# A change to a kernel

A Trainium2 kernel in raw Bass. Each change is traced through the code before it is run; then its result is given, and at the end why.

## The kernel

This version passes the check below. Lines that stand in the diff are not repeated here, as marked.

~~~python
import concourse.bass as bass
from concourse import mybir
from contextlib import ExitStack
def fsmn_ternary_layer(nc, x_in, W1_in, b1_in, W2_in, b2_in, mw_in, w_in, alpha_in, bias_in,
                       ident_in, tapsum_in, out):
    f32 = mybir.dt.float32
    f32r = mybir.dt.float32r
    ALU = mybir.AluOpType
    ACT = mybir.ActivationFunctionType
    AX = mybir.AxisListType
    B, S, D = x_in.shape
    TAPS = mw_in.shape[0] - 1
    P = 128
    KH = D // P
    TILES = B * S // P
    CH = 4
    N = CH * P
    CHUNKS = TILES // CH
    CPB = CHUNKS // B
    L = 32
    Q = P // L
    NB = S // L
    LAGS = (TAPS + L - 2) // L + 1
    LEAD = LAGS - 1
    G = KH * L
    GS = 4
    SLOTS = 4
    USES = G // GS // SLOTS
    RUN = LAGS * L
    WROW = P
# ... lines 31 to 36 stand in the diff
    taps_dram = nc.dram_tensor("padded_taps", [Q, G, WROW], f32, kind="Internal")
    ctx = ExitStack()
    with ctx:
        def sb(name, shape, dt=f32):
            return ctx.enter_context(nc.sbuf_tensor(name, shape, dt))
        def sem(name):
            return ctx.enter_context(nc.semaphore(name))
        x = sb("x", [P, TILES, D])
        p = sb("p", [P, G, B, LEAD + NB])
        runs = sb("runs", [P, G, RUN])
        T = [sb(f"T{s}", [P, GS, LAGS, Q, L]) for s in range(SLOTS)]
        y = sb("y", [P, G, B * NB])
        yT0 = p[:, 0:L, :, :].rearrange("p g b n -> p (g b n)")[:, 0:B * S]
        yT1 = [sb(f"yT1_{j}", [P, N]) for j in range(2)]
        xn = [sb(f"xn{j}", [P, CH, D]) for j in range(2)]
        hi = [[sb(f"hi{j}{h}", [P, N], f32r) for h in range(KH)] for j in range(2)]
        lo = [[sb(f"lo{j}{h}", [P, N], f32r) for h in range(KH)] for j in range(2)]
        ffn = [sb(f"ffn{u}", [P, 2 * D]) for u in range(2)]
        stats = [sb(f"stats{j}", [P, CH, 6]) for j in range(2)]
        meanvar = [sb(f"meanvar{j}", [P, CH, 2]) for j in range(2)]
        var = [sb(f"var{j}", [P, CH]) for j in range(2)]
        std = [sb(f"std{j}", [P, CH]) for j in range(2)]
        rinv = [sb(f"rinv{j}", [P, CH]) for j in range(2)]
        newt = [sb(f"newt{j}", [P, CH]) for j in range(2)]
        newt2 = [sb(f"newt2{j}", [P, CH]) for j in range(2)]
        rstd = [sb(f"rstd{j}", [P, CH]) for j in range(2)]
        shift = [sb(f"shift{j}", [P, CH]) for j in range(2)]
        ident = sb("ident", [P, P])
        ones = sb("ones", [P, P])
        tapsum = sb("tapsum", [TAPS + 2, C_ALL])
        mw = sb("mw", [TAPS + 2, D])
        W1 = sb("W1", [P, KH, D])
        W2 = sb("W2", [P, KH, D])
        W1h, W1l = sb("W1h", [P, KH, D], f32r), sb("W1l", [P, KH, D], f32r)
        W2h, W2l = sb("W2h", [P, KH, D], f32r), sb("W2l", [P, KH, D], f32r)
        w, tern = (ffn[u][:, :].rearrange("p (h d) -> p h d", h=KH) for u in range(2))
        wneg = yT1[0][:, :].rearrange("p (h d) -> p h d", h=KH)
        wabs = sb("wabs", [P, 1])
        warm = sb("warm", [P, 1])
        wT = sb("wT", [P, KH, D], f32r)
        delta = sb("delta", [P, 2])
        alpha = sb("alpha", [P, 1])
        biases = sb("biases", [P, 2, D])
        taps = sb("taps", [P, KH, C_ALL])
        wpad = sb("wpad", [P, KH, WROW])
        xsums = sb("xsums", [P, KH, CHUNKS])
        xsum = sb("xsum", [P, KH, B])
        total = sb("total", [P, KH, B])
        b1sum = sb("b1sum", [P, KH])
        const = sb("const", [P, KH, B])
        constT = sb("constT", [P, KH, B, P])
        tail = sb("tail", [P, KH, TAPS])
        biasrow = sb("biasrow", [P, D])
        rows = sb("rows", [P, B, D])
        edge = sb("edge", [TAPS, D])
        def bank(name):
            return ctx.enter_context(nc.psum_tensor(name, [P, N], f32))
        xT_ps = [bank(f"xT_ps{h}") for h in range(KH)]
# ... lines 95 to 102 stand in the diff
        taps_mm, taps_done, wpad_done, taps_stored = sem("taps_mm"), sem("taps_done"), sem("wpad_done"), sem("taps_stored")
        wabs_done, wsum_mm, delta_done, ndelta_done = sem("wabs_done"), sem("wsum_mm"), sem("delta_done"), sem("ndelta_done")
        wneg_done, tern_done, wT_mm, wT_done = sem("wneg_done"), sem("tern_done"), sem("wT_mm"), sem("wT_done")
        W1h_done, W1l_done, W2h_done, W2l_done = sem("W1h_done"), sem("W1l_done"), sem("W2h_done"), sem("W2l_done")
        runs_loaded = sem("runs_loaded")
        T_built = [sem(f"T_built{s}") for s in range(SLOTS)]
# ... lines 109 to 114 stand in the diff
        pT_mm = [sem(f"pT_mm{h}") for h in range(KH)]
        p_done = [sem(f"p_done{h}") for h in range(KH)]
        o_mm = [sem(f"o_mm{u}") for u in range(2)]
        o_taken = [sem(f"o_taken{u}") for u in range(2)]
        ffn_added = [sem(f"ffn_added{u}") for u in range(2)]
        xsum_done, total_mm, const_a, const_done = sem("xsum_done"), sem("total_mm"), sem("const_a"), sem("const_done")
        constT_done, tail_done, rows_mm, edge_mm = sem("constT_done"), sem("tail_done"), sem("rows_mm"), sem("edge_mm")
        biasrow_done, rows_done, edge_done, rows_added, edge_added = (
            sem("biasrow_done"), sem("rows_done"), sem("edge_done"), sem("rows_added"), sem("edge_added"))
        y_mm = [sem(f"y_mm{u}") for u in range(2)]
        y_done = [sem(f"y_done{u}") for u in range(2)]
        yT0_done, yT1_done = sem("yT0_done"), sem("yT1_done")
        yhi_done = [sem(f"yhi_done{h}") for h in range(KH)]
        ylo_done = [sem(f"ylo_done{h}") for h in range(KH)]
        out_done = [sem(f"out_done{u}") for u in range(2)]
# ... lines 130 to 135 stand in the diff
            engine.tensor_copy(T[s][rows_q, :, :, q, :],
                               runs[rows_q, ds(use * (SLOTS * GS) + s * GS, GS), :].rearrange("p g (l j) -> p g l j", j=L)
                               ).then_inc(T_built[s], 1)
        @block.sync
# ... lines 140 to 154 stand in the diff
                sp.dma_start(taps_dram[q, :, :].rearrange("(h r) x -> r h x", h=KH),
                             wpad[q * L:(q + 1) * L, :, :]).then_inc(taps_stored, 16)
            for k in range(CHUNKS // 2, CHUNKS // 2 + 2):
                load_x(k)
            sp.wait_ge(taps_stored, 16 * Q)
            for q in range(Q):
                sp.dma_start(runs[q * L:(q + 1) * L, :, :],
                             bass.AP(tensor=taps_dram, offset=q * G * WROW, ap=[[1, L], [WROW, G], [1, RUN]])
                             ).then_inc(runs_loaded, 16)
# ... lines 164 to 175 stand in the diff
            nc.gpsimd.memset(wpad[:, :, :], 0.0).then_inc(zeroed, 1)
# ... lines 177 to 200 stand in the diff
            pool.wait_ge(rows_added, 2 * CHUNKS)
            for b in range(B):
                at = x[0:TAPS, b * CPB * CH, :]
                if b:
                    pool.wait_ge(edge_added, b)
                nc.gpsimd.tensor_tensor(at, at, edge[:, :], ALU.add).then_inc(edge_added, 1)
            pool.wait_ge(edge_added, B)
            def y_low(k, j):
# ... lines 209 to 229 stand in the diff
                    act.wait_ge(xT_mm[h], k + 1)
                    if reused and h == 0:
                        act.wait_ge(o_mm[1], k - 1)
                    nc.scalar.activation(hi[j][h][:, :], xT_ps[h][:, :], ACT.Copy,
                                         accum_out=xsums[:, h, ds(k, 1)]).then_inc(hi_done[h], 1)
            def take_ffn(k):
                for u in range(2):
                    act.wait_ge(o_mm[u], k + 1)
                    act.wait_ge(ffn_added[u], k)
                    nc.scalar.activation(ffn[u][:, :], o_ps[u][:, :], ACT.Copy,
# ... lines 240 to 250 stand in the diff
            normalise(1, 1, False)
            act.wait_ge(wT_mm, 1)
            nc.scalar.activation(wT[:, :, :], y_ps[1][:, :].rearrange("p (h o) -> p h o", h=KH),
                                 ACT.Copy).then_inc(wT_done, 1)
# ... lines 255 to 261 stand in the diff
                    normalise(k + 2, j, True)
                take_ffn(k)
            for j in range(2):
                first_phase(j, j)
            with act.Fori(1, CHUNKS // 2 - 1) as i:
# ... lines 267 to 273 stand in the diff
                act.wait_ge(y_mm[s % 2], i * (SLOTS // 2) + s // 2 + 1)
                nc.scalar.activation(y[:, ds(i * (SLOTS * GS) + s * GS, GS), :],
                                     y_ps[s % 2][:, :].rearrange("p (g n) -> p g n", g=GS),
                                     ACT.Copy).then_inc(y_done[s % 2], 1)
            def y_high_first(k, j):
                act.wait_ge(o_mm[1], k + CHUNKS - 1)
                act.wait_ge(yT0_done, k + 1)
                nc.scalar.activation(hi[j][0][:, :], yT0[:, ds(k * N, N)], ACT.Copy).then_inc(yhi_done[0], 1)
            def y_high_second(k, j):
                act.wait_ge(yT1_done, k + 1)
                nc.scalar.activation(hi[j][1][:, :], yT1[j][:, :], ACT.Copy).then_inc(yhi_done[1], 1)
            with act.Fori(0, USES - 1) as i:
                for s in range(SLOTS):
# ... lines 287 to 297 stand in the diff
                    y_high_second(2 * i + j, j)
# ... lines 299 to 332 stand in the diff
                V.tensor_tensor(lo[j][h][:, :], xT_ps[h][:, :], hi[j][h][:, :].bitcast(f32),
                                ALU.subtract).then_inc(lo_done[h], 1)
            def to_filter_layout(k, h):
                dve.wait_ge(pT_mm[h], k + 1)
# ... lines 337 to 356 stand in the diff
            dve.wait_ge(taps_mm, 1)
            V.tensor_copy(wpad[:, :, L - 1:L - 1 + TAPS],
                          y_ps[0][:, 0:KH * C_ALL].rearrange("p (h c) -> p h c", h=KH)[:, :, 0:TAPS]).then_inc(wpad_done, 1)
            V.tensor_copy(taps[:, :, :], y_ps[0][:, 0:KH * C_ALL].rearrange("p (h c) -> p h c", h=KH)).then_inc(taps_done, 1)
            dve.wait_ge(wsum_mm, 1)
            V.tensor_scalar(delta[:, 0:1], y_ps[1][:, 0:1], THRESH, None, ALU.mult).then_inc(delta_done, 1)
            V.tensor_scalar(delta[:, 1:2], y_ps[1][:, 0:1], -THRESH, None, ALU.mult).then_inc(ndelta_done, 1)
            dve.wait_ge(ndelta_done, 1)
            V.tensor_scalar(wneg, w, delta[:, 1:2], None, ALU.is_lt).then_inc(wneg_done, 1)
            dve.wait_ge(wneg_done, 1)
            V.scalar_tensor_tensor(tern, w, delta[:, 0:1], wneg, ALU.is_gt, ALU.subtract).then_inc(tern_done, 1)
            def first_phase(k, j, more=2):
                if more >= 2:
# ... lines 370 to 382 stand in the diff
            for k in range(CHUNKS - 2):
                first_phase(k, k % 2)
            dve.wait_ge(runs_loaded, 16 * Q)
            dve.wait_ge(zeroed, 3 + SLOTS)
            def build_slot(s, i):
                for q in range(Q):
                    build_T(V, s, q, i)
            build_slot(0, 0)
            first_phase(CHUNKS - 2, 0, more=1)
            build_slot(1, 0)
            V.tensor_reduce(xsum[:, :, :], xsums[:, :, :].rearrange("p h (b k) -> p h b k", b=B),
                            axis=AX.X, op=ALU.add).then_inc(xsum_done, 1)
            first_phase(CHUNKS - 1, 1, more=0)
            V.tensor_tensor(b1sum[:, :], taps[:, :, C_B1], taps[:, :, C_SUM], ALU.mult).then_inc(const_a, 1)
            for h in range(KH):
                last = V.tensor_scalar(tail[:, h, :], taps[:, h, C_TAIL:C_TAIL + TAPS], taps[:, h, C_B1:C_B1 + 1], None, ALU.mult)
            last.then_inc(tail_done, 1)
            dve.wait_ge(total_mm, 1)
            for h in range(KH):
                V.scalar_tensor_tensor(total[:, h, :], taps[:, h, C_B1:C_B1 + 1].to_broadcast([P, B]), float(S),
                                       xT_ps[0][:, B * h:B * h + B], ALU.mult, ALU.add).then_inc(const_a, 1)
            dve.wait_ge(const_a, 1 + KH)
            for h in range(KH):
                V.tensor_scalar(const[:, h, :], total[:, h, :], taps[:, h, C_MW0:C_MW0 + 1], b1sum[:, h:h + 1],
                                ALU.mult, ALU.add).then_inc(const_done, 1)
            dve.wait_ge(const_done, KH)
            V.tensor_copy(constT[:, :, :, :], const[:, :, :].unsqueeze(3).to_broadcast([P, KH, B, P])).then_inc(constT_done, 1)
            dve.wait_ge(rows_mm, 1)
            dve.wait_ge(biasrow_done, 1)
            for b in range(B):
                last = V.tensor_tensor(rows[:, b, :], xT_ps[1][:, b * D:(b + 1) * D], biasrow[:, :], ALU.add)
            last.then_inc(rows_done, 1)
            dve.wait_ge(edge_mm, 1)
            V.tensor_copy(edge[:, :], pT_ps[0][0:TAPS, 0:D]).then_inc(edge_done, 1)
            def from_filter_layout(dst, k, h):
                src = y[:, h * L:(h + 1) * L, ds(k * (N // L), N // L)].rearrange("p r n -> p n r")
                return V.transpose(dst.rearrange("p (n i) -> p n i", i=L), src)
            for s in range(2, SLOTS):
                build_slot(s, 0)
            def rebuild_slot(i, s):
                dve.wait_ge(y_mm[s % 2], (i - 1) * (SLOTS // 2) + s // 2 + 1)
                build_slot(s, i)
            assert USES // KH + 1 == USES - 1
            with dve.Fori(1, USES - 1) as i:
                for s in range(SLOTS):
                    rebuild_slot(i, s)
            dve.wait_ge(W2h_done, 1)
            V.tensor_tensor(W2l[:, :, :], W2[:, :, :], W2h[:, :, :].bitcast(f32), ALU.subtract).then_inc(W2l_done, 1)
            for u in range(2):
                dve.wait_ge(y_done[u], G // GS // KH // 2)
            for s in range(SLOTS):
                rebuild_slot(USES - 1, s)
                for k in range(s * CHUNKS // SLOTS, (s + 1) * CHUNKS // SLOTS):
                    from_filter_layout(yT0[:, ds(k * N, N)], k, 0).then_inc(yT0_done, 1)
            for u in range(2):
                dve.wait_ge(y_done[u], G // GS // 2)
            def y_transposed(k, j):
                if k >= 2:
                    dve.wait_ge(ylo_done[1], k - 1)
                from_filter_layout(yT1[j][:, :], k, 1).then_inc(yT1_done, 1)
            def y_low(k, j):
                dve.wait_ge(yhi_done[1], k + 1)
                V.tensor_tensor(lo[j][1][:, :], yT1[j][:, :], hi[j][1][:, :].bitcast(f32),
                                ALU.subtract).then_inc(ylo_done[1], 1)
            def finish(k, u):
                dve.wait_ge(o_mm[u], k + CHUNKS + 1)
                at = x[:, chunk_tiles(k, 2 * u, 2), :]
                V.tensor_tensor(at, out_ps[k % 2][u][:, :].rearrange("p (t c) -> p t c", t=2), at,
                                ALU.add).then_inc(out_done[u], 1)
            for k in range(2):
                y_transposed(k, k)
                y_low(k, k)
# ... lines 455 to 472 stand in the diff
                        last = nc.tensor.transpose(xT_ps[h][:, t * P:(t + 1) * P], xn[j][:, t, h * P:(h + 1) * P], ident[:, :])
                    last.then_inc(xT_mm[h], 1)
            def project(k, j):
                for h in range(KH):
                    pe.wait_ge(p_done[h], k)
                    hs = slice(h * P, (h + 1) * P)
                    for d in range(KH):
                        if h == 0:
                            pe.wait_ge(hi_done[d], k + 1)
                        mm(pT_ps[h][:, :], W1h[:, d, hs], hi[j][d][:, :], start=(d == 0), stop=False)
                        mm(pT_ps[h][:, :], W1l[:, d, hs], hi[j][d][:, :], start=False, stop=False)
                    for d in range(KH):
                        if h == 0:
# ... lines 486 to 493 stand in the diff
                        for d in range(KH):
                            mm(o_ps[u][:, t * D:(t + 1) * D], hi[j][d][:, cols], wT[:, d, :], start=(d == 0), stop=False)
# ... lines 496 to 504 stand in the diff
            for h in range(KH):
                last = mm(y_ps[0][:, h * C_ALL:(h + 1) * C_ALL], mw[:, h * P:(h + 1) * P], tapsum[:, :], start=True, stop=True)
# ... lines 507 to 516 stand in the diff
            pe.wait_ge(tern_done, 1)
            for d in range(KH):
# ... lines 519 to 532 stand in the diff
                    last = mm(xT_ps[0][:, B * h:B * h + B], W1[:, d, h * P:(h + 1) * P], xsum[:, d, :],
                              start=(d == 0), stop=(d == KH - 1))
            last.then_inc(total_mm, 1)
            def filter_slot(i, s):
                pe.wait_ge(T_built[s], Q * (i + 1))
                pe.wait_ge(y_done[s % 2], i * (SLOTS // 2) + s // 2)
                for g in range(GS):
                    for lag in range(LAGS):
                        moving = p[:, ds(i * (SLOTS * GS) + s * GS + g, 1), :, LEAD - lag:LEAD - lag + NB]
                        last = mm(y_ps[s % 2][:, g * B * NB:(g + 1) * B * NB], T[s][:, g, lag, :, :].rearrange("p q j -> p (q j)"),
                                  moving.rearrange("p g b n -> p (g b) n"), start=(lag == 0), stop=(lag == LAGS - 1))
                last.then_inc(y_mm[s % 2], 1)
            for h in range(KH):
                pe.wait_ge(p_done[h], CHUNKS)
            pe.wait_ge(zeroed, 3 + SLOTS)
            filter_slot(0, 0)
            pe.wait_ge(W2_loaded, 16)
            pe.wait_ge(constT_done, 1)
            pe.wait_ge(tail_done, 1)
            for b in range(B):
                for h in range(KH):
                    last = mm(xT_ps[1][:, b * D:(b + 1) * D], constT[:, h, b, :], W2[:, h, :], start=(h == 0), stop=(h == KH - 1))
            last.then_inc(rows_mm, 1)
            for h in range(KH):
                last = mm(pT_ps[0][0:TAPS, 0:D], tail[:, h, :], W2[:, h, :], start=(h == 0), stop=(h == KH - 1))
            last.then_inc(edge_mm, 1)
            for s in range(1, SLOTS):
                filter_slot(0, s)
# ... lines 561 to 571 stand in the diff
                    for u in range(2):
                        if h == 0 and reused:
# ... lines 574 to 592 stand in the diff
    import numpy as np
    m = np.zeros((taps + 2, 2 * taps + 3), np.float32)
    for d in range(taps):
        m[1 + d, d] = 1
        m[0, d] = -1
        m[1 + d, taps:taps + d] = -1
        m[0, taps + d] = taps - 1 - d
    m[1:taps + 1, 2 * taps] = 1
    m[0, 2 * taps] = -taps
    m[0, 2 * taps + 1] = 1
    m[taps + 1, 2 * taps + 2] = 1
    return {"ident": np.eye(128, dtype=np.float32), "tapsum": m}
def kernel(**inputs):
    import numpy as np
    import concourse.bacc as bacc
    from concourse.bass_utils import run_bass_kernel_spmd
    nc = bacc.Bacc("TRN2", target_bir_lowering=False, num_devices=1)
    arrays, args = {}, []
    consts = _constants(inputs["L0_attn_memory_weights"].shape[0] - 1)
    for name, a in [(n, inputs[n]) for n in _INS] + list(consts.items()):
        a = np.ascontiguousarray(a)
        arrays[f"in_{name}_dram"] = a
        args.append(nc.dram_tensor(f"in_{name}_dram", a.shape, mybir.dt.from_np(a.dtype), kind="ExternalInput").ap())
    shape = inputs["L0_attn_input_data"].shape
    args.append(nc.dram_tensor("out_dram", shape, mybir.dt.float32, kind="ExternalOutput").ap())
    fsmn_ternary_layer(nc, *args)
    r = run_bass_kernel_spmd(nc, [arrays], core_ids=[0])
    return r.results[0]["out_dram"]
~~~

## The check

Each version is built for the chip and then run in the instruction-level simulator with its race detector on. The run must end, and the outputs must be finite and agree with the reference within bounds. A version can fail by a data race, a semaphore race, a deadlock, NaN or inf, wrong values, a read of memory that it has not written, or a refusal by the build. The simulator fills memory that was never written with NaN and refuses most reads of bytes that still belong to an earlier tile.

## Change 1, to the kernel above

~~~diff
--- before.py
+++ after.py
@@ -31,6 +31,7 @@
     assert L - 1 + RUN <= WROW
     C_TAPS, C_TAIL, C_SUM, C_MW0, C_B1, C_ALL = 0, TAPS, 2 * TAPS, 2 * TAPS + 1, 2 * TAPS + 2, 2 * TAPS + 3
     EPS = 1e-5
+    WARM = 16
     THRESH = 0.7 / (D * D)
     x_dram = x_in.rearrange("b (t p) c -> p (b t) c", p=P)
     out_dram = out.rearrange("b (t p) c -> p (b t) c", p=P)
@@ -95,8 +96,10 @@
         pT_ps = [bank(f"pT_ps{h}") for h in range(KH)]
         o_ps = [bank(f"o_ps{u}") for u in range(2)]
         y_ps = [bank(f"y_ps{u}") for u in range(2)]
-        out_ps = [o_ps, xT_ps]
+        out_ps = [xT_ps, o_ps]
+        last_ps = y_ps[0][:, 0:D]
         x_loaded = [sem(f"x_loaded{k}") for k in range(CHUNKS)]
+        x0_loaded = [sem(f"x0_loaded{u}") for u in range(2)]
         W1_loaded, ident_loaded, mw_loaded = sem("W1_loaded"), sem("ident_loaded"), sem("mw_loaded")
         w_loaded, W2_loaded, small_loaded = sem("w_loaded"), sem("W2_loaded"), sem("small_loaded")
         zeroed = sem("zeroed")
@@ -109,6 +112,7 @@
         stats_done, agg_done, var_done, std_done = sem("stats_done"), sem("agg_done"), sem("var_done"), sem("std_done")
         rinv_done, newt_done, newt2_done, rstd_done = sem("rinv_done"), sem("newt_done"), sem("newt2_done"), sem("rstd_done")
         shift_done, xn_done = sem("shift_done"), sem("xn_done")
+        xn0_done = [sem(f"xn0_done{e}") for e in range(2)]
         xT_mm = [sem(f"xT_mm{h}") for h in range(KH)]
         hi_done = [sem(f"hi_done{h}") for h in range(KH)]
         lo_done = [sem(f"lo_done{h}") for h in range(KH)]
@@ -130,6 +134,7 @@
         out_stored = sem("out_stored")
         ds = bass.ds
         chunk_tiles = lambda k, first=0, count=CH: ds(k * CH + first, count)
+        turn = lambda k: k + 2
         block = ctx.enter_context(nc.Block())
         def build_T(engine, s, q, use):
             rows_q = slice(q * L, (q + 1) * L)
@@ -140,15 +145,20 @@
         def _(sp):
             def load_x(k):
                 sp.dma_start(x[:, k * CH:(k + 1) * CH, :], x_dram[:, k * CH:(k + 1) * CH, :]).then_inc(x_loaded[k], 16)
-            load_x(0)
+            for u in range(2):
+                sp.dma_start(x[:, 2 * u:2 * u + 2, :], x_dram[:, 2 * u:2 * u + 2, :]).then_inc(x0_loaded[u], 16)
+            sp.dma_start(W1[:, :, :], W1_in.rearrange("(h p) c -> p h c", p=P)).then_inc(W1_loaded, 16)
             sp.dma_start(ident[:, :], ident_in).then_inc(ident_loaded, 16)
-            sp.dma_start(W1[:, :, :], W1_in.rearrange("(h p) c -> p h c", p=P)).then_inc(W1_loaded, 16)
             load_x(1)
             sp.dma_start(w, w_in.rearrange("(h p) d -> p h d", p=P)).then_inc(w_loaded, 16)
             sp.dma_start(mw[0:TAPS + 1, :], mw_in).then_inc(mw_loaded, 16)
             sp.dma_start(mw[TAPS + 1:TAPS + 2, :], b1_in.rearrange("(a c) -> a c", a=1)).then_inc(mw_loaded, 16)
             sp.dma_start(tapsum[:, :], tapsum_in).then_inc(mw_loaded, 16)
-            for k in range(2, CHUNKS // 2):
+            load_x(2)
+            sp.dma_start(alpha[:, :], alpha_in.partition_broadcast(P)).then_inc(small_loaded, 16)
+            sp.dma_start(biases[:, 0, :], b2_in.partition_broadcast(P)).then_inc(small_loaded, 16)
+            sp.dma_start(biases[:, 1, :], bias_in.partition_broadcast(P)).then_inc(small_loaded, 16)
+            for k in range(3, CHUNKS // 2):
                 load_x(k)
             sp.wait_ge(wpad_done, 1)
             for q in range(Q):
@@ -164,12 +174,18 @@
             for k in range(CHUNKS // 2 + 2, CHUNKS):
                 load_x(k)
             sp.dma_start(W2[:, :, :], W2_in.rearrange("(h p) c -> p h c", p=P)).then_inc(W2_loaded, 16)
-            with sp.Fori(0, CHUNKS) as k:
+            def store(k, u):
+                sp.wait_ge(out_done[u], k + 1)
+                sp.dma_start(out_dram[:, chunk_tiles(k, 2 * u, 2), :], x[:, chunk_tiles(k, 2 * u, 2), :]
+                             ).then_inc(out_stored, 16)
+            with sp.Fori(0, CHUNKS - 1) as k:
                 for u in range(2):
-                    sp.wait_ge(out_done[u], k + 1)
-                    sp.dma_start(out_dram[:, chunk_tiles(k, 2 * u, 2), :], x[:, chunk_tiles(k, 2 * u, 2), :]
-                                 ).then_inc(out_stored, 16)
-            sp.wait_ge(out_stored, 16 * 2 * CHUNKS)
+                    store(k, u)
+            store(CHUNKS - 1, 0)
+            for t in range(2):
+                sp.wait_ge(out_done[1], CHUNKS + t)
+                sp.dma_start(out_dram[:, TILES - 2 + t, :], x[:, TILES - 2 + t, :]).then_inc(out_stored, 16)
+            sp.wait_ge(out_stored, 16 * (2 * CHUNKS + 1))
         @block.gpsimd
         def _(pool):
             nc.gpsimd.memset(ones[:, :], 1.0).then_inc(zeroed, 1)
@@ -177,24 +193,23 @@
             for s in range(SLOTS):
                 nc.gpsimd.memset(T[s][:, :, :, :, :], 0.0).then_inc(zeroed, 1)
             nc.gpsimd.memset(p[:, :, :, 0:LEAD], 0.0).then_inc(zeroed, 1)
-            pool.dma_start(alpha[:, :], alpha_in.partition_broadcast(P)).then_inc(small_loaded, 16)
-            pool.dma_start(biases[:, 0, :], b2_in.partition_broadcast(P)).then_inc(small_loaded, 16)
-            pool.dma_start(biases[:, 1, :], bias_in.partition_broadcast(P)).then_inc(small_loaded, 16)
+            pool.wait_ge(W1h_done, 1)
+            nc.gpsimd.tensor_tensor(W1l[:, :, :], W1[:, :, :], W1h[:, :, :].bitcast(f32), ALU.subtract).then_inc(W1l_done, 1)
             pool.wait_ge(small_loaded, 16 * 3)
             nc.gpsimd.tensor_tensor(biasrow[:, :], biases[:, 0, :], biases[:, 1, :], ALU.add).then_inc(biasrow_done, 1)
-            with pool.Fori(0, CHUNKS) as k:
+            def add_ffn(k):
                 for u in range(2):
                     pool.wait_ge(o_taken[u], k + 1)
                     at = x[:, chunk_tiles(k, 2 * u, 2), :]
                     nc.gpsimd.tensor_tensor(at, at, ffn[u][:, :].rearrange("p (t c) -> p t c", t=2),
                                             ALU.add).then_inc(ffn_added[u], 1)
-            pool.wait_ge(ffn_added[1], CHUNKS)
-            pool.wait_ge(ffn_added[1], CHUNKS)
+            with pool.Fori(0, CHUNKS - 1) as k:
+                add_ffn(k)
             pool.wait_ge(rows_done, 1)
             for b in range(B):
                 with pool.Fori(0, 2 * CPB) as k:
                     at = x[:, ds(k * 2 + b * (2 * 2 * CPB), 2), :]
-                    pool.wait_ge(ffn_added[1], CHUNKS)
+                    pool.wait_ge(ffn_added[1], CHUNKS - 1)
                     nc.gpsimd.tensor_tensor(at, at, rows[:, b:b + 1, :].to_broadcast([P, 2, D]),
                                             ALU.add).then_inc(rows_added, 1)
             pool.wait_ge(edge_done, 1)
@@ -209,21 +224,26 @@
                 pool.wait_ge(yhi_done[0], k + 1)
                 nc.gpsimd.tensor_tensor(lo[j][0][:, :], yT0[:, ds(k * N, N)], hi[j][0][:, :].bitcast(f32),
                                         ALU.subtract).then_inc(ylo_done[0], 1)
-            with pool.Fori(0, CHUNKS // 2) as i:
+            for j in range(2):
+                y_low(j, j)
+            add_ffn(CHUNKS - 1)
+            with pool.Fori(1, CHUNKS // 2) as i:
                 for j in range(2):
                     y_low(2 * i + j, j)
         @block.scalar
         def _(act):
-            def root(k, j):
-                act.wait_ge(var_done, k + 1)
-                nc.scalar.activation(std[j][:, :], var[j][:, :], ACT.Sqrt).then_inc(std_done, 1)
+            def root(n, j, tiles=slice(0, CH)):
+                act.wait_ge(var_done, n)
+                nc.scalar.activation(std[j][:, tiles], var[j][:, tiles], ACT.Sqrt).then_inc(std_done, 1)
+            def normalise_tile(k, j, t):
+                return nc.scalar.activation(xn[j][:, t, :], x[:, k * CH + t, :], ACT.Identity,
+                                            bias=shift[j][:, t:t + 1], scale=rstd[j][:, t:t + 1])
             def normalise(k, j, reused):
-                act.wait_ge(shift_done, k + 1)
+                act.wait_ge(shift_done, turn(k))
                 if reused:
                     act.wait_ge(xT_mm[KH - 1], k - 1)
                 for t in range(CH):
-                    last = nc.scalar.activation(xn[j][:, t, :], x[:, k * CH + t, :], ACT.Identity,
-                                                bias=shift[j][:, t:t + 1], scale=rstd[j][:, t:t + 1])
+                    last = normalise_tile(k, j, t)
                 last.then_inc(xn_done, 1)
             def x_high(k, j, reused):
                 for h in range(KH):
@@ -240,11 +260,14 @@
                                          scale=alpha[:, 0:1]).then_inc(o_taken[u], 1)
             act.wait_ge(zeroed, 1)
             nc.scalar.activation(warm[:, :], ones[:, 0:1], ACT.Sqrt)
+            root(1, 0, slice(0, 2))
             act.wait_ge(W1_loaded, 16)
             nc.scalar.activation(W1h[:, :, :], W1[:, :, :], ACT.Copy).then_inc(W1h_done, 1)
-            root(0, 0)
-            normalise(0, 0, False)
-            root(1, 1)
+            root(2, 0, slice(2, CH))
+            act.wait_ge(shift_done, 1)
+            for t in range(2):
+                normalise_tile(0, 0, t).then_inc(xn0_done[0], 1)
+            root(turn(1), 1)
             act.wait_ge(w_loaded, 16)
             nc.scalar.activation(wneg, w, ACT.Abs, accum_out=wabs[:, 0:1]).then_inc(wabs_done, 1)
             x_high(0, 0, False)
@@ -255,7 +278,7 @@
             act.wait_ge(small_loaded, 16 * 3)
             def first_phase(k, j, more=2):
                 if more >= 2:
-                    root(k + 2, j)
+                    root(turn(k + 2), j)
                 if more >= 1:
                     x_high(k + 1, 1 - j, True)
                 if more >= 2:
@@ -267,7 +290,6 @@
                 for j in range(2):
                     first_phase(2 * i + j, j)
             first_phase(CHUNKS - 2, 0, more=1)
-            first_phase(CHUNKS - 1, 1, more=0)
             act.wait_ge(W2_loaded, 16)
             nc.scalar.activation(W2h[:, :, :], W2[:, :, :], ACT.Copy).then_inc(W2h_done, 1)
             def take_y(i, s):
@@ -287,11 +309,12 @@
                     take_y(i, s)
             for s in range(SLOTS - 1):
                 take_y(USES - 1, s)
-            for j in range(2):
-                y_high_first(j, j)
+            y_high_first(0, 0)
             take_y(USES - 1, SLOTS - 1)
-            for j in range(2):
-                y_high_second(j, j)
+            y_high_second(0, 0)
+            take_ffn(CHUNKS - 1)
+            y_high_first(1, 1)
+            y_high_second(1, 1)
             with act.Fori(1, CHUNKS // 2) as i:
                 for j in range(2):
                     y_high_first(2 * i + j, j)
@@ -299,34 +322,40 @@
         @block.vector
         def _(dve):
             V = nc.vector
+            def tile_statistics(k, j, tiles):
+                for t in tiles:
+                    last = V.bn_stats(stats[j][:, t, :], x[:, k * CH + t, :])
+                last.then_inc(stats_done, 1)
+            def aggregate(n, j, tiles):
+                dve.wait_ge(stats_done, n)
+                for t in tiles:
+                    last = V.bn_aggr(meanvar[j][:, t, :], stats[j][:, t, :])
+                last.then_inc(agg_done, 1)
+            def variance(n, j, tiles=slice(0, CH)):
+                dve.wait_ge(agg_done, n)
+                V.tensor_scalar(var[j][:, tiles], meanvar[j][:, tiles, 1], EPS, None, ALU.add).then_inc(var_done, 1)
             def statistics(k, j):
                 dve.wait_ge(x_loaded[k], 16)
-                for t in range(CH):
-                    last = V.bn_stats(stats[j][:, t, :], x[:, k * CH + t, :])
-                last.then_inc(stats_done, 1)
-                dve.wait_ge(stats_done, k + 1)
-                for t in range(CH):
-                    last = V.bn_aggr(meanvar[j][:, t, :], stats[j][:, t, :])
-                last.then_inc(agg_done, 1)
-                dve.wait_ge(agg_done, k + 1)
-                V.tensor_scalar(var[j][:, :], meanvar[j][:, :, 1], EPS, None, ALU.add).then_inc(var_done, 1)
-            def invert(k, j):
-                dve.wait_ge(std_done, k + 1)
-                V.reciprocal(rinv[j][:, :], std[j][:, :]).then_inc(rinv_done, 1)
-            def newton_a(k, j):
-                dve.wait_ge(rinv_done, k + 1)
-                V.scalar_tensor_tensor(newt[j][:, :], rinv[j][:, :], -0.5, rinv[j][:, :],
+                tile_statistics(k, j, range(CH))
+                aggregate(turn(k), j, range(CH))
+                variance(turn(k), j)
+            def invert(n, j, tiles=slice(0, CH)):
+                dve.wait_ge(std_done, n)
+                V.reciprocal(rinv[j][:, tiles], std[j][:, tiles]).then_inc(rinv_done, 1)
+            def newton_a(n, j, tiles=slice(0, CH)):
+                dve.wait_ge(rinv_done, n)
+                V.scalar_tensor_tensor(newt[j][:, tiles], rinv[j][:, tiles], -0.5, rinv[j][:, tiles],
                                        ALU.mult, ALU.mult).then_inc(newt_done, 1)
-            def newton_b(k, j):
-                dve.wait_ge(newt_done, k + 1)
-                V.tensor_tensor(newt2[j][:, :], newt[j][:, :], var[j][:, :], ALU.mult).then_inc(newt2_done, 1)
-            def newton_c(k, j):
-                dve.wait_ge(newt2_done, k + 1)
-                V.scalar_tensor_tensor(rstd[j][:, :], newt2[j][:, :], 1.5, rinv[j][:, :],
+            def newton_b(n, j, tiles=slice(0, CH)):
+                dve.wait_ge(newt_done, n)
+                V.tensor_tensor(newt2[j][:, tiles], newt[j][:, tiles], var[j][:, tiles], ALU.mult).then_inc(newt2_done, 1)
+            def newton_c(n, j, tiles=slice(0, CH)):
+                dve.wait_ge(newt2_done, n)
+                V.scalar_tensor_tensor(rstd[j][:, tiles], newt2[j][:, tiles], 1.5, rinv[j][:, tiles],
                                        ALU.add, ALU.mult).then_inc(rstd_done, 1)
-            def shifts(k, j):
-                dve.wait_ge(rstd_done, k + 1)
-                V.scalar_tensor_tensor(shift[j][:, :], meanvar[j][:, :, 0], -1.0, rstd[j][:, :],
+            def shifts(n, j, tiles=slice(0, CH)):
+                dve.wait_ge(rstd_done, n)
+                V.scalar_tensor_tensor(shift[j][:, tiles], meanvar[j][:, tiles, 0], -1.0, rstd[j][:, tiles],
                                        ALU.mult, ALU.mult).then_inc(shift_done, 1)
             def x_low(k, j, h):
                 dve.wait_ge(hi_done[h], k + 1)
@@ -337,20 +366,35 @@
                 dst = p[:, h * L:(h + 1) * L, ds(k // CPB, 1), ds((k % CPB) * (N // L) + LEAD, N // L)]
                 V.transpose(dst.rearrange("p r b n -> p (b n) r"),
                             pT_ps[h][:, :].rearrange("p (n i) -> p n i", i=L)[:, :, ::-1]).then_inc(p_done[h], 1)
-            statistics(0, 0)
-            invert(0, 0)
-            newton_a(0, 0)
-            newton_b(0, 0)
-            newton_c(0, 0)
-            shifts(0, 0)
+            a, b = slice(0, 2), slice(2, CH)
+            dve.wait_ge(x0_loaded[0], 16)
+            tile_statistics(0, 0, range(2))
+            aggregate(1, 0, range(2))
+            variance(1, 0, a)
+            dve.wait_ge(x0_loaded[1], 16)
+            tile_statistics(0, 0, range(2, CH))
+            invert(1, 0, a)
+            aggregate(2, 0, range(2, CH))
+            newton_a(1, 0, a)
+            variance(2, 0, b)
+            newton_b(1, 0, a)
+            newton_c(1, 0, a)
+            shifts(1, 0, a)
+            invert(2, 0, b)
+            newton_a(2, 0, b)
+            newton_b(2, 0, b)
+            newton_c(2, 0, b)
+            shifts(2, 0, b)
+            dve.wait_ge(shift_done, 2)
+            for t in range(2, CH):
+                V.tensor_scalar(xn[0][:, t, :], x[:, t, :], rstd[0][:, t:t + 1], shift[0][:, t:t + 1],
+                                ALU.mult, ALU.add).then_inc(xn0_done[1], 1)
             statistics(1, 1)
-            dve.wait_ge(W1h_done, 1)
-            V.tensor_tensor(W1l[:, :, :], W1[:, :, :], W1h[:, :, :].bitcast(f32), ALU.subtract).then_inc(W1l_done, 1)
-            invert(1, 1)
-            newton_a(1, 1)
-            newton_b(1, 1)
-            newton_c(1, 1)
-            shifts(1, 1)
+            invert(turn(1), 1)
+            newton_a(turn(1), 1)
+            newton_b(turn(1), 1)
+            newton_c(turn(1), 1)
+            shifts(turn(1), 1)
             x_low(0, 0, 0)
             x_low(0, 0, 1)
             dve.wait_ge(zeroed, 2)
@@ -370,13 +414,13 @@
                     statistics(k + 2, j)
                 to_filter_layout(k, 0)
                 if more >= 2:
-                    invert(k + 2, j)
+                    invert(turn(k + 2), j)
                 to_filter_layout(k, 1)
                 if more >= 2:
-                    newton_a(k + 2, j)
-                    newton_b(k + 2, j)
-                    newton_c(k + 2, j)
-                    shifts(k + 2, j)
+                    newton_a(turn(k + 2), j)
+                    newton_b(turn(k + 2), j)
+                    newton_c(turn(k + 2), j)
+                    shifts(turn(k + 2), j)
                 if more >= 1:
                     x_low(k + 1, 1 - j, 0)
                     x_low(k + 1, 1 - j, 1)
@@ -455,18 +499,26 @@
             y_transposed(2, 0)
             dve.wait_ge(rows_added, 2 * CHUNKS)
             dve.wait_ge(edge_added, B)
-            for k in range(CHUNKS):
+            for k in range(CHUNKS - 1):
                 finish(k, 0)
                 if k + 3 < CHUNKS:
                     y_transposed(k + 3, (k + 3) % 2)
                 finish(k, 1)
                 if k + 2 < CHUNKS:
                     y_low(k + 2, k % 2)
+            for u in range(2):
+                dve.wait_ge(ffn_added[u], CHUNKS)
+            finish(CHUNKS - 1, 0)
+            for t in range(2):
+                dve.wait_ge(o_mm[1], 2 * CHUNKS + t)
+                at = x[:, TILES - 2 + t, :]
+                V.tensor_tensor(at, last_ps[:, :] if t else out_ps[(CHUNKS - 1) % 2][1][:, 0:D], at,
+                                ALU.add).then_inc(out_done[1], 1)
         @block.tensor
         def _(pe):
             mm = nc.tensor.matmul
             def transposes(k, j):
-                pe.wait_ge(xn_done, k + 1)
+                pe.wait_ge(xn_done, k)
                 for h in range(KH):
                     pe.wait_ge(lo_done[h], k)
                     for t in range(CH):
@@ -486,8 +538,8 @@
                             pe.wait_ge(lo_done[d], k + 1)
                         last = mm(pT_ps[h][:, :], W1h[:, d, hs], lo[j][d][:, :], start=False, stop=(d == KH - 1))
                     last.then_inc(pT_mm[h], 1)
-            def feed_forward(k, j):
-                for u in range(2):
+            def feed_forward(k, j, pairs=range(2)):
+                for u in pairs:
                     pe.wait_ge(o_taken[u], k)
                     for t in range(2):
                         cols = slice((2 * u + t) * P, (2 * u + t + 1) * P)
@@ -496,9 +548,16 @@
                             last = mm(o_ps[u][:, t * D:(t + 1) * D], lo[j][d][:, cols], wT[:, d, :],
                                       start=False, stop=(d == KH - 1))
                     last.then_inc(o_mm[u], 1)
+            pe.wait_ge(zeroed, 1)
+            for _ in range(WARM):
+                mm(y_ps[1][:, 0:P], ones[:, :], ones[:, :], start=True, stop=True)
             pe.wait_ge(ident_loaded, 16)
-            transposes(0, 0)
-            pe.wait_ge(zeroed, 1)
+            for t in range(CH):
+                pe.wait_ge(xn0_done[t // 2], t % 2 + 1)
+                for h in range(KH):
+                    last = nc.tensor.transpose(xT_ps[h][:, t * P:(t + 1) * P], xn[0][:, t, h * P:(h + 1) * P], ident[:, :])
+                    if t == CH - 1:
+                        last.then_inc(xT_mm[h], 1)
             pe.wait_ge(wabs_done, 1)
             mm(y_ps[1][:, 0:1], ones[:, :], wabs[:, :], start=True, stop=True).then_inc(wsum_mm, 1)
             pe.wait_ge(mw_loaded, 16 * 3)
@@ -507,10 +566,9 @@
             last.then_inc(taps_mm, 1)
             pe.wait_ge(W1l_done, 1)
             pe.wait_ge(W1h_done, 1)
-            def first_phase(k, j, more=True):
+            def first_phase(k, j):
                 project(k, j)
-                if more:
-                    transposes(k + 1, 1 - j)
+                transposes(k + 1, 1 - j)
                 feed_forward(k, j)
             project(0, 0)
             transposes(1, 1)
@@ -519,14 +577,19 @@
                 for o in range(KH):
                     last = nc.tensor.transpose(y_ps[1][:, d * D + o * P:d * D + (o + 1) * P], tern[:, o, d * P:(d + 1) * P], ident[:, :])
             last.then_inc(wT_mm, 1)
+            project(1, 1)
             pe.wait_ge(wT_done, 1)
             feed_forward(0, 0)
-            first_phase(1, 1)
+            transposes(2, 0)
+            feed_forward(1, 1)
             with pe.Fori(1, CHUNKS // 2 - 1) as i:
                 for j in range(2):
                     first_phase(2 * i + j, j)
-            first_phase(CHUNKS - 2, 0)
-            first_phase(CHUNKS - 1, 1, more=False)
+            project(CHUNKS - 2, 0)
+            transposes(CHUNKS - 1, 1)
+            feed_forward(CHUNKS - 2, 0, [0])
+            project(CHUNKS - 1, 1)
+            feed_forward(CHUNKS - 2, 0, [1])
             pe.wait_ge(xsum_done, 1)
             for h in range(KH):
                 for d in range(KH):
@@ -561,11 +624,10 @@
             with pe.Fori(1, USES) as i:
                 for s in range(SLOTS):
                     filter_slot(i, s)
+            feed_forward(CHUNKS - 1, 1)
             pe.wait_ge(W2l_done, 1)
-            for u in range(2):
-                pe.wait_ge(o_taken[u], CHUNKS)
             pe.wait_ge(rows_done, 1)
-            def output(k, j, reused=True):
+            def output(k, j, reused=True, final=False):
                 for h in range(KH):
                     pe.wait_ge(yhi_done[h], k + 1)
                     pe.wait_ge(ylo_done[h], k + 1)
@@ -574,19 +636,26 @@
                             pe.wait_ge(out_done[u], k - 1)
                         for t in range(2):
                             cols = slice((2 * u + t) * P, (2 * u + t + 1) * P)
-                            dst = out_ps[j][u][:, t * D:(t + 1) * D]
-                            mm(dst, hi[j][h][:, cols], W2h[:, h, :], start=(h == 0 and t == 0), stop=False,
+                            alone = final and u == 1 and t == 1
+                            dst = last_ps[:, :] if alone else out_ps[j][u][:, t * D:(t + 1) * D]
+                            mm(dst, hi[j][h][:, cols], W2h[:, h, :], start=(h == 0 and (t == 0 or alone)), stop=False,
                                skip_group_check=True)
                             mm(dst, hi[j][h][:, cols], W2l[:, h, :], start=False, stop=False, skip_group_check=True)
                             last = mm(dst, lo[j][h][:, cols], W2h[:, h, :], start=False, stop=(h == KH - 1),
                                       skip_group_check=True)
+                            if final and h == KH - 1 and u == 1 and t == 0:
+                                last.then_inc(o_mm[u], 1)
                         if h == KH - 1:
                             last.then_inc(o_mm[u], 1)
-            for j in range(2):
-                output(j, j, False)
-            with pe.Fori(1, CHUNKS // 2) as i:
+            output(0, 0, reused=False)
+            for u in range(2):
+                pe.wait_ge(o_taken[u], CHUNKS)
+            output(1, 1, reused=False)
+            with pe.Fori(1, CHUNKS // 2 - 1) as i:
                 for j in range(2):
                     output(2 * i + j, j)
+            output(CHUNKS - 2, 0)
+            output(CHUNKS - 1, 1, final=True)
 _INS = ["L0_attn_input_data", "L0_attn_W1", "L0_attn_bias1", "L0_attn_W2", "L0_attn_bias2",
         "L0_attn_memory_weights", "L0_ffn_weight", "L0_ffn_alpha", "L0_ffn_bias"]
 def _constants(taps):
~~~

### Trace

1. Hunks in order.
- `WARM = 16`.
- `out_ps` swapped to `[xT_ps, o_ps]`; `last_ps` in `y_ps[0]`; semaphores `x0_loaded`, `xn0_done`; `turn(k) = k + 2`.
- SP: chunk 0 loaded in halves; `alpha`/`biases` loads moved from Pool; last store split per tile.
- Pool: takes `W1l`; `add_ffn(CHUNKS - 1)` deferred behind `y_low(0)`, `y_low(1)`; `ffn_added[1]` wait lowered to `CHUNKS - 1`.
- ACT: `root` by halves; tiles 0, 1 of chunk 0; `take_ffn(CHUNKS - 1)` moved between `y_high_second(0, 0)` and `y_high_first(1, 1)`.
- DVE: statistics chain by halves; tiles 2, 3 of `xn[0]`; split last `finish`.
- PE: warm-up into `y_ps[1]`; `xn_done` wait now `k`; reordering; `feed_forward(CHUNKS - 1, 1)` after the filter; `final` output.

2. Shapes. `w` is `[P, 2*D]` viewed as `[P, KH, D]`, so KH = 2, D = 256. G = 64, USES = 4, and the assert gives 4 // 2 + 1 = 3 = USES - 1. `y_ps` holds GS·B·NB = 512, so B·S = 4096, TILES = 32, CHUNKS = 8. B is not printed.

3. Statistics counts. Chunk 0 raises each chain semaphore to 1, then 2; chunk 1 waits for turn(1) = 3, chunk 7 for 9. Deadlock between ACT and DVE? ACT `root(1)` needs `var_done` 1, given before DVE's `invert(1)`. `root(2)` needs `var_done` 2; `variance(2, 0, b)` precedes `invert(2)`. No cycle. `xn_done` now starts at chunk 1, so `transposes(k)` waiting `k` matches for k = 1 and k = 7. PE's chunk-0 waits are `xn0_done[0]` 1, 2, then `xn0_done[1]` 1, 2, one producer each. ACT reads x tiles 0, 1 behind `shift_done` 1, downstream of `x0_loaded[0]`.

4. `W1l` on Pool: all three operands are SBUF, legal for GpSimd as to memory. `W1h_done` follows ACT's `W1_loaded` wait, and PE still waits `W1l_done`. `small_loaded` keeps three DMAs, waited at the full 48. `zeroed` 1 is still the `ones` memset, covering the warm-up reads. The warm-up and the `wsum` matmul both write `y_ps[1]` on PE; the Trainium skill's "TensorE: Matmul & The Clock Gate" states matmuls start and end in program order, and the DVE reads behind `wsum_mm`.

5. PE reorder, early. `project(1, 1)` needs `p_done` 1, `hi_done` 2, `lo_done` 2. ACT's `x_high(1)` sits in `first_phase(0)` after the `wT` copy and `root(4)`; `wT_mm` is issued before `project(1, 1)`. With `h == 0` it waits `o_mm[1] >= 0`, trivially. DVE reaches `x_low(1)` after `invert(4)`. None needs `feed_forward(0)`. `transposes(2, 0)` needs `xn_done` 2, from `normalise(2)`, which precedes `take_ffn(0)`. `x_high(2)` overwrites `hi[0]` after `o_mm[1] >= 1`; `x_low(2)` follows via `hi_done`.

6. PE reorder, late. `project(7, 1)` precedes `feed_forward(6, 0, [1])` and needs `hi_done` 8. `x_high(7)` waits `o_mm[1] >= 6`, met by `feed_forward(5)`. `take_ffn(6)` follows on ACT. Free of cycles.

7. Deferred `feed_forward(7, 1)`. It reads `hi[1]`, `lo[1]`. `y_high_first(1, 1)` waits `o_mm[1] >= 1 + 8 - 1 = 8`, the count that call produces. `lo[1][0]` and `lo[1][1]` are written behind `yhi_done` 2. `y_high_first(0, 0)` waits 7, from `feed_forward(6)`. `take_ffn(7)` waits `o_mm[u] >= 8`; could `output(0)` supply it? Its increments come later on the same engine, 9 onward. It also waits `ffn_added[u] >= 7`, met by Pool's first loop. Pool's `y_low(1)` needs `yhi_done[0]` 2, which ACT gives after `take_ffn(7)`, and `take_ffn(7)` needs nothing later from Pool. PE's `output(1)` needs `ylo_done` 2 and `o_taken` 8: both reachable.

8. Bank swap. `output(0)` writes `xT_ps`. The `total` read of `xT_ps[0]` and the `rows` read of `xT_ps[1]` precede `rows_done` through `const_a` and `constT_done`; PE waits `rows_done`. Its `start=(h == 0 and t == 0)` clears the bank's bits. `output(1)` writes `o_ps` after `o_taken[u] >= 8`. ACT reading `o_ps` while PE writes `xT_ps` is a different bank. `finish(k)` waits `k + 9` and reads `out_ps[k % 2]`, consistent with j.

9. Final group. `last_ps` is `y_ps[0]`, last read by `take_y(3, 2)`. DVE's `y_done[u] >= 8` precedes `y_transposed`, upstream of `yhi_done[1]`, which PE waited in earlier outputs. `alone` at h = 0 sets `start`, clearing only `y_ps[0]`'s bank. `o_mm[1]`: 8 after the feed-forwards, 15 after `output(6)`, 16 for t = 0, 17 for t = 1; DVE waits 16 and 17. `out_done[1]` ends at 9; SP waits 8, 9. Stores: 14 + 1 + 2 = 17, equal to `2 * CHUNKS + 1`. DVE reads `o_ps[1]` at 16 while PE writes `y_ps[0]`, separate banks.

10. Pool's in-place adds to `x`, first part. The rows loop waits `ffn_added[1] >= 7` and adds over all tiles, including 28 to 31. Tiles of chunks 0 to 6, u = 0: `ffn_added[0]` is not waited on Pool directly, but ACT's `take_ffn(k)` waits `ffn_added[u] >= k`, and Pool waited `o_taken[0] >= 7`, covering chunks 0 to 5. Chunk 6, u = 0 was issued before the u = 1 add on the same partitions, whose completion is waited. Does the rows add to tiles 28..31 collide with ACT's `normalise(7)` read? `rows_done` descends from `total_mm`, after `transposes(7)`, after `xn_done` 7. DVE's `bn_stats` of chunk 7 is upstream as well.

11. Pool, `add_ffn(7)`. It reads and writes tiles 28..31 after the rows adds did. Pool has `pool.wait_ge(rows_added, 2 * CHUNKS)` and `pool.wait_ge(edge_added, B)` before `y_low`, so those writes are complete. `ffn[u]` is read behind `o_taken[u] >= 8`. The sum x + rows + ffn only changes order of addition. DVE's `finish(7, 0)` and the split tail wait `ffn_added[u] >= 8`.

12. Removed waits. `pool.wait_ge(ffn_added[1], CHUNKS)` is replaced as in steps 10 and 11. PE's `o_taken` wait moved behind `output(0)`, which no longer touches `o_ps`. DVE's `W1h_done` wait guarded only `W1l`. Does `wneg`, an alias of `yT1[0]`, or `w`/`tern` in `ffn` shift? `take_ffn(0)` follows `o_mm` 1, after `wT_done`, after the `tern` transposes.

13. DVE neighbours in the split chain. `aggregate(2)` writes `meanvar[0]` tiles 2, 3 while half a reads tiles 0, 1: disjoint columns, each read behind its own count. The new `tensor_scalar` uses two f32 pointer scalars, written behind `shift_done` 2 (and `rstd_done` 2), computing x·rstd + shift as ACT does. `x_low(2)` rewriting and `normalise(2)` overwriting `xn[0]` follow `xT_mm[1] >= 1`. `root(4)` overwrites `std[0]` behind `var_done` 4, after DVE's waits on `rinv_done`. `lo[j][0]` overwrites in the output phase follow `yhi_done[0]`, behind `o_mm[1] >= k + 7`, which is `output(k - 2)`.

14. Weighing. Counts agree at first, middle and last trips, and no cycle or unordered bank access was found. The riskiest new access is `add_ffn(CHUNKS - 1)` on tiles 28..31, closed by Pool's `rows_added` wait before it and DVE's `ffn_added[u] >= CHUNKS` after it. Residual risks are the unprinted `y_ps[1]` ordering at the `tern` transposes and the f32r write on Pool. The forecast is a pass.

Verdict before the run: it passes the check (chance of passing: 77 in 100).

### Result

The version passed the check.

## Why change 1 passed

A near version failed with a data race:

~~~text
PsumBankConflict: PSUM bank conflict (core 0): DVE READ(o_ps1) and the earlier PE WRITE(o_ps1) both use PSUM bank 5, partitions 0-31, and nothing orders them: the earlier instruction is PE instruction #705 and engine DVE is only synchronized with PE instructions through #702.
Prior Instruction I-2116 :  PE Matmult out=[dt.float32@o_ps1_set+256:[[512, 128], [1, 256]]] in=[dt.float32r@W2h_set+256:[[512, 128], [1, 256]], dt.float32r@lo11_set+384:[[512, 128], [1, 128]]] start_tensor_calc=False stop_tensor_calc=True tile_size=(128, 128) tile_position=(0, 0)  update:S[o_mm1]++1
[cut]
~~~

From that version to this one:

~~~diff
--- before.py
+++ after.py
@@ -98,4 +98,5 @@
         y_ps = [bank(f"y_ps{u}") for u in range(2)]
         out_ps = [xT_ps, o_ps]
+        last_ps = y_ps[0][:, 0:D]
         x_loaded = [sem(f"x_loaded{k}") for k in range(CHUNKS)]
         x0_loaded = [sem(f"x0_loaded{u}") for u in range(2)]
@@ -512,5 +513,6 @@
                 dve.wait_ge(o_mm[1], 2 * CHUNKS + t)
                 at = x[:, TILES - 2 + t, :]
-                V.tensor_tensor(at, out_ps[(CHUNKS - 1) % 2][1][:, t * D:(t + 1) * D], at, ALU.add).then_inc(out_done[1], 1)
+                V.tensor_tensor(at, last_ps[:, :] if t else out_ps[(CHUNKS - 1) % 2][1][:, 0:D], at,
+                                ALU.add).then_inc(out_done[1], 1)
         @block.tensor
         def _(pe):
@@ -635,6 +637,7 @@
                         for t in range(2):
                             cols = slice((2 * u + t) * P, (2 * u + t + 1) * P)
-                            dst = out_ps[j][u][:, t * D:(t + 1) * D]
-                            mm(dst, hi[j][h][:, cols], W2h[:, h, :], start=(h == 0 and t == 0), stop=False,
+                            alone = final and u == 1 and t == 1
+                            dst = last_ps[:, :] if alone else out_ps[j][u][:, t * D:(t + 1) * D]
+                            mm(dst, hi[j][h][:, cols], W2h[:, h, :], start=(h == 0 and (t == 0 or alone)), stop=False,
                                skip_group_check=True)
                             mm(dst, hi[j][h][:, cols], W2l[:, h, :], start=False, stop=False, skip_group_check=True)
~~~

The tightest place is the split tail. PE increments `o_mm[1]` to 16 on tile t = 0's last matmul, then runs three more matmuls for t = 1, the last raising it to 17. The DVE's `dve.wait_ge(o_mm[1], 2 * CHUNKS + t)` lets the t = 0 read of `o_ps[1]` start at 16. It holds because `dst = last_ps[:, :] if alone else ...` sends t = 1 to `y_ps[0]`, another bank, and `(t == 0 or alone)` gives that group its own `start`.

The near version wrote t = 1 into `o_ps[1]` columns 256 to 511. The message matches: the DVE is ordered with PE through #702, the write is #705, three later, at `o_ps1_set+256` from `lo11_set+384`, with `update:S[o_mm1]++1`. The DVE read is the t = 0 add over columns 0 to 255: the t = 1 add waits for count 17, which this write itself raises.

The deciding rule comes from the message and from the Trainium skill's "PSUM — Partial Sum Buffer": two engines on one bank and quadrant collide even at disjoint columns, and on trn2 this raises an error and can corrupt the read. The earlier `finish` calls read `out_ps` only after both tiles' single `o_mm[u]` increment. A chip run of either version: not run.

The trace in hindsight. Step 9 decided it: counts 16 and 17 recount correctly, and "separate banks" is the fact the near version's conflict isolates. Step 13 is true but names too weak an ordering for one of its two writes: "`x_low(2)` rewriting ... follow `xT_mm[1] >= 1`". `x_low(2)` waits `hi_done` 3, behind `xT_mm` 3 and `o_mm[1] >= 1`; only `normalise(2)` waits `xT_mm[1] >= 1`. Step 14 ranked `add_ffn(CHUNKS - 1)` riskiest; the near run points to the tail bank. Step 14 was wrong to call the `y_ps[1]` ordering at the `tern` transposes unprinted: `pe.wait_ge(tern_done, 1)` stands before them, and the DVE raises `tern_done` after its two `delta` reads of `y_ps[1]`, behind its `ndelta_done` and `wneg_done` waits. The pass settles, in the build and the simulator only, the f32r write on Pool.

To carry over. When a matmul group's completion increment is moved earlier so that part of a PSUM tile is read sooner, check that every PE write issued after that increment, and not held behind a wait for that read, lands in another bank or quadrant, and that the moved group gets its own `start` if no other group is open in its new bank and quadrant.
